# First version of a one-layer post-norm decoder (low-rank self-attention, masked cross-attention, top-2 MoE with shared expert) as a hand-synchronised five-engine pipeline

A Trainium2 kernel in raw Bass, reviewed for correctness before it was run.

## The reference

~~~python
import numpy as np
import jax
import jax.numpy as jnp
def _softmax(x, axis=-1):
    return jax.nn.softmax(x, axis=axis)
def _gelu(x):
    return jax.nn.gelu(x, approximate=True)
def _silu(x):
    return jax.nn.silu(x)
def _sigmoid(x):
    return jax.nn.sigmoid(x)
def _layernorm(x, axis=-1, eps=1e-05):
    m = jnp.mean(x, axis=axis, keepdims=True)
    v = jnp.var(x, axis=axis, keepdims=True)
    return (x - m) / jnp.sqrt(v + eps)
def _scatter_add(tgt, idx, src, axis=0):
    return tgt.at[idx].add(src)
def _segment_sum(src, seg, n):
    return jax.ops.segment_sum(src, seg, n)
kernel_name = 'mk_decoder_postln_d1_seqx_r8_298774'
def setup_inputs(seed: int=0):
    np.random.seed(seed)
    _w = jnp.asarray
    def _rec_inputs():
        import jax
        import jax.numpy as jnp
        _rk = jax.random.key(seed)
        x = -0.0002928 + 1 * jax.random.normal(jax.random.fold_in(_rk, 1), (8, 256, 128), jnp.float32)
        _lenS = 256 - jax.random.randint(jax.random.fold_in(_rk, 7), (8,), 0, max(1, 256 // 4) + 1, jnp.int32)
        _lenS2 = 64 - jax.random.randint(jax.random.fold_in(_rk, 8), (8,), 0, max(1, 64 // 4) + 1, jnp.int32)
        _ctx_1024P = jax.random.normal(jax.random.fold_in(_rk, 11), (8, 16, 128), jnp.float32)
        _ctx_1024c = jax.random.dirichlet(jax.random.fold_in(_rk, 511), 0.3 * jnp.ones((16,), jnp.float32), (8, 64))
        _ctx_1024t = jnp.einsum('bsk,bkd->bsd', _ctx_1024c, _ctx_1024P)
        _ctx_1024t = _ctx_1024t * jax.lax.rsqrt(jnp.mean(jnp.square(_ctx_1024t)) + 1e-12) * 0.953939
        ctx_1024 = -1.39393e-06 + 0.999914 * (_ctx_1024t + 0.3 * jax.random.normal(jax.random.fold_in(_rk, 611), (8, 64, 128), jnp.float32))
        _validS = jnp.arange(256)[None, :] < _lenS[:, None]
        _validS2 = jnp.arange(64)[None, :] < _lenS2[:, None]
        _causal = jnp.tril(jnp.ones((256, 256), dtype=bool))
        mask_SxS2_bk0 = jnp.logical_not(jnp.broadcast_to(_validS2[0:1, :], (256, 64)))
        return (x, ctx_1024, mask_SxS2_bk0)
    x, ctx_1024, mask_SxS2_bk0 = _rec_inputs()
    def _L0_attn_setup():
        import jax, jax.numpy as jnp
        import numpy as np
        B, S, D, H, R = (8, 128, 128, 8, 32)
        DH = D // H
        def _lowrank(xh, U, V, b):
            t = jnp.einsum('bshd,hrd->bshr', xh, V)
            return jnp.einsum('bshr,hdr->bshd', t, U) + b
        key = jax.random.key(seed)
        ks = jax.random.split(key, 10)
        p = lambda k, shape: jax.random.normal(k, shape, dtype=jnp.float32) * 0.02
        return {'x': jax.random.normal(ks[0], (B, S, D), dtype=jnp.float32), 'Uq': p(ks[1], (H, DH, R)), 'Vq': p(ks[2], (H, R, DH)), 'bq': p(ks[3], (H, DH)), 'Uk': p(ks[4], (H, DH, R)), 'Vk': p(ks[5], (H, R, DH)), 'bk': p(ks[6], (H, DH)), 'Uv': p(ks[7], (H, DH, R)), 'Vv': p(ks[8], (H, R, DH)), 'bv': p(ks[9], (H, DH))}
    _L0_attn_all = _L0_attn_setup()
    _L0_attn_in = {k: v for k, v in _L0_attn_all.items() if k in ('Uq', 'Vq', 'bq', 'Uk', 'Vk', 'bk', 'Uv', 'Vv', 'bv')}
    del _L0_attn_all
    def _L0_xattn_setup():
        import jax, jax.numpy as jnp
        import numpy as np
        D_MODEL = 128
        N_HEADS = 16
        HEAD_DIM = D_MODEL // N_HEADS
        B, SQ, SK = (2, 256, 256)
        def _split_heads(x):
            b, s, _ = x.shape
            return x.reshape(b, s, N_HEADS, HEAD_DIM).transpose(0, 2, 1, 3)
        key = jax.random.key(seed)
        ks = jax.random.split(key, 12)
        init = 0.02
        inp = {'queries': jax.random.normal(ks[0], (B, SQ, D_MODEL), jnp.float32), 'keys': jax.random.normal(ks[1], (B, SK, D_MODEL), jnp.float32), 'values': jax.random.normal(ks[2], (B, SK, D_MODEL), jnp.float32), 'Wq': jax.random.normal(ks[3], (D_MODEL, D_MODEL), jnp.float32) * init, 'bq': jnp.zeros((D_MODEL,), jnp.float32), 'Wk': jax.random.normal(ks[4], (D_MODEL, D_MODEL), jnp.float32) * init, 'bk': jnp.zeros((D_MODEL,), jnp.float32), 'Wv': jax.random.normal(ks[5], (D_MODEL, D_MODEL), jnp.float32) * init, 'bv': jnp.zeros((D_MODEL,), jnp.float32), 'Wo': jax.random.normal(ks[6], (D_MODEL, D_MODEL), jnp.float32) * init, 'bo': jnp.zeros((D_MODEL,), jnp.float32), 'mask': jnp.tril(jnp.ones((SQ, SK), dtype=bool))}
        return inp
    _L0_xattn_all = _L0_xattn_setup()
    _L0_xattn_in = {k: v for k, v in _L0_xattn_all.items() if k in ('Wq', 'bq', 'Wk', 'bk', 'Wv', 'bv', 'Wo', 'bo')}
    del _L0_xattn_all
    def _L0_ffn_setup():
        import jax, jax.numpy as jnp
        import numpy as np
        D, H, E, K, S = (128, 256, 8, 2, 1)
        B, L = (4, 256)
        key = jax.random.key(seed)
        ks = jax.random.split(key, 9)
        std = 0.02
        return {'x': jax.random.normal(ks[0], (B, L, D), dtype=jnp.float32), 'router_w': jax.random.normal(ks[1], (E, D), dtype=jnp.float32) * std, 'experts_bias': jnp.zeros((E,), dtype=jnp.float32), 'w1': jax.random.normal(ks[2], (E, D, H), dtype=jnp.float32) * std, 'w3': jax.random.normal(ks[3], (E, D, H), dtype=jnp.float32) * std, 'w2': jax.random.normal(ks[4], (E, H, D), dtype=jnp.float32) * std, 'sw1': jax.random.normal(ks[5], (S, D, H), dtype=jnp.float32) * std, 'sw3': jax.random.normal(ks[6], (S, D, H), dtype=jnp.float32) * std, 'sw2': jax.random.normal(ks[7], (S, H, D), dtype=jnp.float32) * std}
    _L0_ffn_all = _L0_ffn_setup()
    _L0_ffn_in = {k: v for k, v in _L0_ffn_all.items() if k in ('router_w', 'experts_bias', 'w1', 'w3', 'w2', 'sw1', 'sw3', 'sw2')}
    del _L0_ffn_all
    return {'x': x, 'ctx_1024': ctx_1024, 'mask_SxS2_bk0': mask_SxS2_bk0, 'L0_attn_Uq': _L0_attn_in['Uq'], 'L0_attn_Vq': _L0_attn_in['Vq'], 'L0_attn_bq': _L0_attn_in['bq'], 'L0_attn_Uk': _L0_attn_in['Uk'], 'L0_attn_Vk': _L0_attn_in['Vk'], 'L0_attn_bk': _L0_attn_in['bk'], 'L0_attn_Uv': _L0_attn_in['Uv'], 'L0_attn_Vv': _L0_attn_in['Vv'], 'L0_attn_bv': _L0_attn_in['bv'], 'L0_xattn_Wq': _L0_xattn_in['Wq'], 'L0_xattn_bq': _L0_xattn_in['bq'], 'L0_xattn_Wk': _L0_xattn_in['Wk'], 'L0_xattn_bk': _L0_xattn_in['bk'], 'L0_xattn_Wv': _L0_xattn_in['Wv'], 'L0_xattn_bv': _L0_xattn_in['bv'], 'L0_xattn_Wo': _L0_xattn_in['Wo'], 'L0_xattn_bo': _L0_xattn_in['bo'], 'L0_ffn_router_w': _L0_ffn_in['router_w'], 'L0_ffn_experts_bias': _L0_ffn_in['experts_bias'], 'L0_ffn_w1': _L0_ffn_in['w1'], 'L0_ffn_w3': _L0_ffn_in['w3'], 'L0_ffn_w2': _L0_ffn_in['w2'], 'L0_ffn_sw1': _L0_ffn_in['sw1'], 'L0_ffn_sw3': _L0_ffn_in['sw3'], 'L0_ffn_sw2': _L0_ffn_in['sw2']}
def reference(x, ctx_1024, mask_SxS2_bk0, L0_attn_Uq, L0_attn_Vq, L0_attn_bq, L0_attn_Uk, L0_attn_Vk, L0_attn_bk, L0_attn_Uv, L0_attn_Vv, L0_attn_bv, L0_xattn_Wq, L0_xattn_bq, L0_xattn_Wk, L0_xattn_bk, L0_xattn_Wv, L0_xattn_bv, L0_xattn_Wo, L0_xattn_bo, L0_ffn_router_w, L0_ffn_experts_bias, L0_ffn_w1, L0_ffn_w3, L0_ffn_w2, L0_ffn_sw1, L0_ffn_sw3, L0_ffn_sw2):
    import jax
    import jax.numpy as jnp
    def _L0_attn_ref(x, Uq, Vq, bq, Uk, Vk, bk, Uv, Vv, bv):
        import jax, jax.numpy as jnp
        import numpy as np
        B, S, D, H, R = (8, 128, 128, 8, 32)
        DH = D // H
        def _lowrank(xh, U, V, b):
            t = jnp.einsum('bshd,hrd->bshr', xh, V)
            return jnp.einsum('bshr,hdr->bshd', t, U) + b
        b_, s_, _ = x.shape
        xh = x.reshape(b_, s_, H, DH)
        q = _lowrank(xh, Uq, Vq, bq)
        k = _lowrank(xh, Uk, Vk, bk)
        v = _lowrank(xh, Uv, Vv, bv)
        scores = jnp.einsum('bqhd,bkhd->bhqk', q, k) / DH ** 0.5
        attn = jax.nn.softmax(scores, axis=-1)
        out = jnp.einsum('bhqk,bkhd->bqhd', attn, v)
        return out.reshape(b_, s_, D)
    def _L0_xattn_ref(queries, keys, values, Wq, bq, Wk, bk, Wv, bv, Wo, bo, mask):
        import jax, jax.numpy as jnp
        import numpy as np
        D_MODEL = 128
        N_HEADS = 16
        HEAD_DIM = D_MODEL // N_HEADS
        B, SQ, SK = (2, 256, 256)
        def _split_heads(x):
            b, s, _ = x.shape
            return x.reshape(b, s, N_HEADS, HEAD_DIM).transpose(0, 2, 1, 3)
        q = _split_heads(queries @ Wq + bq)
        k = _split_heads(keys @ Wk + bk)
        v = _split_heads(values @ Wv + bv)
        scale = 1.0 / np.sqrt(HEAD_DIM).astype(np.float32)
        scores = jnp.einsum('bhqd,bhkd->bhqk', q, k) * scale
        neg = jnp.finfo(scores.dtype).min
        scores = jnp.where(mask[None, None, :, :], scores, neg)
        probs = jax.nn.softmax(scores, axis=-1)
        out = jnp.einsum('bhqk,bhkd->bhqd', probs, v)
        b, h, sq, hd = out.shape
        out = out.transpose(0, 2, 1, 3).reshape(b, sq, h * hd)
        return out @ Wo + bo
    def _L0_ffn_ref(x, router_w, experts_bias, w1, w3, w2, sw1, sw3, sw2):
        import jax, jax.numpy as jnp
        import numpy as np
        D, H, E, K, S = (128, 256, 8, 2, 1)
        B, L = (4, 256)
        b, l, d = x.shape
        xf = x.reshape(-1, d)
        sg = jnp.einsum('td,sdh->tsh', xf, sw1)
        su = jnp.einsum('td,sdh->tsh', xf, sw3)
        shared_out = jnp.einsum('tsh,shd->td', jax.nn.silu(sg) * su, sw2)
        logits = xf @ router_w.T + experts_bias
        rw, sel = jax.lax.top_k(logits, K)
        rw = jax.nn.softmax(rw.astype(jnp.float32), axis=-1).astype(x.dtype)
        cw = (jax.nn.one_hot(sel, E, dtype=x.dtype) * rw[..., None]).sum(axis=1)
        g = jnp.einsum('td,edh->teh', xf, w1)
        u = jnp.einsum('td,edh->teh', xf, w3)
        eo = jax.nn.silu(g) * u
        moe_out = jnp.einsum('te,teh,ehd->td', cw, eo, w2)
        return (moe_out + shared_out).reshape(b, l, d)
    x = _layernorm(x + _L0_attn_ref(x, L0_attn_Uq, L0_attn_Vq, L0_attn_bq, L0_attn_Uk, L0_attn_Vk, L0_attn_bk, L0_attn_Uv, L0_attn_Vv, L0_attn_bv), axis=-1)
    x = _layernorm(x + _L0_xattn_ref(x, ctx_1024, ctx_1024, L0_xattn_Wq, L0_xattn_bq, L0_xattn_Wk, L0_xattn_bk, L0_xattn_Wv, L0_xattn_bv, L0_xattn_Wo, L0_xattn_bo, mask_SxS2_bk0), axis=-1)
    x = _layernorm(x + _L0_ffn_ref(x, L0_ffn_router_w, L0_ffn_experts_bias, L0_ffn_w1, L0_ffn_w3, L0_ffn_w2, L0_ffn_sw1, L0_ffn_sw3, L0_ffn_sw2), axis=-1)
    return x
_drawn_inputs = setup_inputs
def setup_inputs(seed=0):
    import zlib
    import numpy as np
    out = dict(_drawn_inputs(seed))
    spreads = {'L0_xattn_bq': (0.0, 0.8),
     'L0_xattn_bk': (0.0, 0.8),
     'L0_xattn_bv': (0.0, 0.36),
     'L0_xattn_bo': (0.0, 0.1),
     'L0_ffn_experts_bias': (0.0, 0.8)}
    factors = {'L0_attn_Uq': 8.0,
     'L0_attn_Vq': 8.0,
     'L0_attn_bq': 8.0,
     'L0_attn_Uk': 8.0,
     'L0_attn_Vk': 8.0,
     'L0_attn_Uv': 8.0,
     'L0_attn_Vv': 8.0,
     'L0_xattn_Wq': 8.0,
     'L0_xattn_Wk': 8.0,
     'L0_ffn_router_w': 8.0,
     'L0_ffn_w1': 8.0,
     'L0_ffn_w3': 8.0,
     'L0_ffn_w2': 8.0,
     'L0_ffn_sw1': 6.958,
     'L0_ffn_sw3': 6.877,
     'L0_ffn_sw2': 6.887}
    for name, (base, spread) in spreads.items():
        noise = np.random.default_rng([zlib.crc32(name.encode()), seed]).standard_normal(out[name].shape)
        drawn = base * np.exp(spread * noise) if base else spread * noise
        out[name] = jnp.asarray(drawn.astype(out[name].dtype))
    for name, factor in factors.items():
        out[name] = (out[name] * factor).astype(out[name].dtype)
    return out
~~~

## The kernel

A first version; none has passed the check yet.

The kernel runs the whole decoder layer on one core, with batches software-pipelined four deep: projections, self-attention, the cross-attention query and row maximum, then cross-attention output, each a step apart. Queries and keys are split into three bf16 parts and stacked along the contraction axis, so that one bf16 matmul gives near-fp32 scores. The mask and the negated row maximum ride along as extra contraction rows. Softmax sums come from a ones column in V, and reciprocal square roots use `pow` on GpSimd. The MoE then runs over four 512-token groups, with the shared expert as a ninth expert of weight 1.

~~~python
from contextlib import ExitStack
import concourse.bass as bass
from concourse import mybir
from concourse.alu_op_type import AluOpType as ALU
F32 = mybir.dt.float32
BF16 = mybir.dt.bfloat16
U32 = mybir.dt.uint32
U8 = mybir.dt.uint8
ACT = mybir.ActivationFunctionType
AX_X = mybir.AxisListType.X
P = 128
B, S, D = 8, 256, 128
QT = S // P
NT = B * QT
H1, DH1, R1 = 8, 16, 32
H2, DH2, SK = 16, 8, 64
PAIRS = H2 // 2
E, HF = 8, 256
CH = HF // P
GT = 512
NG = B * S // GT
NE = E + 1
EPS = 1e-5
SCALE1 = 1.0 / DH1 ** 0.5
SCALE2 = 1.0 / DH2 ** 0.5
MASKED = -(2.0 ** 100)
TERMS = [(0, 0), (0, 1), (0, 2), (1, 0), (1, 1), (2, 0)]
NTERM = len(TERMS)
K1 = NTERM * DH1
M1 = K1
K1M = K1 + 2
C2 = SK
K2 = SK + NTERM * DH2
K2M = K2 + 2
SPLIT_STEPS = 4
LN_STEPS = 9
LN_STATS = 7
FIRST_FULL, LAST_FULL = 3, B - 1
N_STEPS = B + 3
def pipeline(eng, step):
    def at(s):
        return [s - k if 0 <= s - k < B else None for k in range(4)]
    for s in range(FIRST_FULL):
        step(at(s))
    with eng.Fori(FIRST_FULL, LAST_FULL + 1) as s:
        step([s - k for k in range(4)])
    for s in range(LAST_FULL + 1, N_STEPS):
        step(at(s))
def on(b):
    return b is not None
def wait_alone(eng, sem, value, carrier):
    eng.wait_ge(sem, value)
    if not isinstance(value, int):
        eng.sem_inc(carrier, 1)
def decoder_kernel(nc, t):
    ctx = ExitStack()
    with ctx:
        def sb(name, shape, dt=F32):
            return ctx.enter_context(nc.sbuf_tensor(name, shape, dt))
        def pb(name, shape, dt=F32):
            return ctx.enter_context(nc.psum_tensor(name, shape, dt))
        def sem(name):
            return ctx.enter_context(nc.semaphore(name))
        ident = sb("ident", [P, P])
        identb = sb("identb", [P, P], BF16)
        headmask = sb("headmask", [P, 2, H1])
        lowV = sb("lowV", [P, 3, 2, DH1])
        lowU = sb("lowU", [P, 3, 2, DH1])
        wqkv = sb("wqkv", [P, 3, P])
        bqk = sb("bqk", [P, 2])
        bvB = sb("bvB", [P, P])
        boB = sb("boB", [P, P])
        wx = sb("wx", [P, 4, P])
        bx = sb("bx", [P, 3])
        ctxT = sb("ctxT", [P, B * SK])
        maskT = sb("maskT", [SK, S], U8)
        maskneg = sb("maskneg", [SK, S], BF16)
        neghalf = sb("neghalf", [P, QT])
        xT = sb("xT", [P, S])
        xres = sb("xres", [P, NT, P])
        x1 = sb("x1", [P, QT, P])
        x2 = sb("x2", [P, QT, P])
        x2T = sb("x2T", [P, B * S])
        qk32 = sb("qk32", [P, 2 * S])
        qkparts = sb("qkparts", [P, 3, 2 * S], BF16)
        qkrest = sb("qkrest", [P, 2 * S])
        q2_32 = sb("q2_32", [P, S])
        q2parts = sb("q2parts", [P, 3, S], BF16)
        q2rest = sb("q2rest", [P, S])
        k2_32, k2parts = qk32, qkparts
        qS = sb("qS", [K1M, 2, H1, S], BF16)
        kS = sb("kS", [K1M, 2, H1, S], BF16)
        q2S = sb("q2S", [K2M, H2, S], BF16)
        k2S = sb("k2S", [K2M, H2, B * SK], BF16)
        k2cur = sb("k2cur", [K2M, H2, SK], BF16)
        vaug = sb("vaug", [P, QT, H1, 32])
        v2aug = sb("v2aug", [P, B, PAIRS, 32])
        v2cur = sb("v2cur", [P, PAIRS, 32])
        probs1 = sb("probs1", [P, H1, 2 * S])
        probs2 = sb("probs2", [P, 4, 2 * S])
        bdV, bdU = (probs2[:].rearrange("p a q -> p (a q)")[:, i * 6 * P:(i + 1) * 6 * P]
                    .rearrange("p (i c d) -> p i c d", i=3, c=2) for i in range(2))
        mx1 = sb("mx1", [P, QT, H1])
        mx2 = sb("mx2", [P, QT, H2])
        mneg1 = sb("mneg1", [P, QT, 2 * H1], BF16)
        mneg2 = sb("mneg2", [P, QT, 2 * H2], BF16)
        mrow1 = sb("mrow1", [2 * H1, S], BF16)
        mrow2 = sb("mrow2", [2 * H2, S], BF16)
        o1s = sb("o1s", [P, 2, S])
        o2s = sb("o2s", [P, 2, S])
        rsum1 = sb("rsum1", [P, QT * H1])
        rsum2 = sb("rsum2", [P, QT * H2])
        att1 = sb("att1", [P, QT * H1, DH1])
        att2 = sb("att2", [P, QT * H2, DH2])
        att2T = sb("att2T", [P, S])
        y1 = sb("y1", [P, QT, P])
        y2 = sb("y2", [P, QT, P])
        st1 = sb("st1", [P, QT, 6])
        st2 = sb("st2", [P, QT, 6])
        mv1 = sb("mv1", [P, QT, 2])
        mv2 = sb("mv2", [P, QT, 2])
        ve1 = sb("ve1", [P, QT])
        ve2 = sb("ve2", [P, QT])
        rs1 = sb("rs1", [P, QT])
        rs2 = sb("rs2", [P, QT])
        x1Ts = sb("x1Ts", [P, S])
        w1 = sb("w1", [P, NE, HF])
        w3 = sb("w3", [P, NE, HF])
        w2 = sb("w2", [P, NE, CH, P])
        rwT = sb("rwT", [P, E])
        ebB = sb("ebB", [P, E])
        iotaE = sb("iotaE", [P, E])
        logits = sb("logits", [P, NT, E])
        top = sb("top", [P, NT, 8])
        topi = sb("topi", [P, NT, 8], U32)
        topf = sb("topf", [P, NT, 2])
        gap = sb("gap", [P, NT])
        rw = sb("rw", [P, NT, 2])
        den = sb("den", [P, NT])
        pick = sb("pick", [P, NT, E])
        cw = sb("cw", [P, NT, NE])
        hid, silu = probs1[:, 0:2 * CH, :], probs1[:, 2 * CH:2 * CH + 2, :]
        acc = xres
        yout = sb("yout", [P, NT, P])
        st3 = sb("st3", [P, NT, 6])
        mv3 = sb("mv3", [P, NT, 2])
        ve3 = sb("ve3", [P, NT])
        rs3 = sb("rs3", [P, NT])
        nh3 = sb("nh3", [P, NT])
        ps_max = [pb(f"ps_max{i}", [P, 512]) for i in range(2)]
        ps_exp = [pb(f"ps_exp{i}", [P, 512]) for i in range(3)]
        ps_pv = pb("ps_pv", [P, 512])
        ps_in = pb("ps_in", [P, 512])
        ps_post = pb("ps_post", [P, 512])
        dram_qk = nc.dram_tensor("qk_parts", [B, P, 3, 2 * S], BF16).ap()
        dram_q2 = nc.dram_tensor("q2_parts", [B, P, 3, S], BF16).ap()
        dram_k2 = nc.dram_tensor("k2_parts", [P, 3, B * SK], BF16).ap()
        dram_m1 = nc.dram_tensor("m1_rows", [B, 2 * H1, S], BF16).ap()
        dram_m2 = nc.dram_tensor("m2_rows", [B, 2 * H2, S], BF16).ap()
        names = """loaded_low loaded_wx loaded_x loaded_res loaded_ffn
            consts_set ones_set bd_built w_ready w_kept k2_ready k2_kept k2_split k2_out k2_stacked v2_ready v2_kept
            mask_set rows_set res_set
            qk_ready qk_kept qk_split qk_out qk_stacked v_ready v_kept
            max_ready max_done m_split mT_ready mT_kept m_out m_stacked
            sc_ready exp_done pv1_done o1_kept o1T_ready ln1 rstd1 res1 k2cur_set v2cur_set acc_set x1T_ready x1T_kept
            q2_ready q2_kept q2_split q2_out q2_stacked
            xmax_ready xmax_done m2_split m2T_ready m2T_kept m2_out m2_stacked
            xsc_ready xexp_done pv2_done o2_kept o2T_ready ln2 att2T_ready att2T_kept wo_ready rstd2
            x2T_ready x2T_kept
            lg_ready route gap_exp up_ready silu_done hid_done down_ready acc_done ln3 rstd3 stored carrier""".split()
        s = {n: sem(n) for n in names}
        block = ctx.enter_context(nc.Block())
        class Steps:
            def __init__(self, eng, name, base=0):
                self.eng, self.sem, self.base, self.k = eng, s[name], base, 0
            def inc(self, ins):
                ins.then_inc(self.sem, 1)
                self.k += 1
            def wait(self):
                wait_alone(self.eng, self.sem, self.base + self.k, s["carrier"])
            def then(self, ins):
                self.inc(ins)
                self.wait()
        def tiles_of(buf, b):
            return buf[:, bass.ds(b * QT, QT), :]
        def tokens_of(buf, b, n=S):
            return buf[:, bass.ds(b * n, n)]
        @block.sync
        def _(sp):
            def load(dst, src, name):
                sp.dma_start(dst, src).then_inc(s[name], 16)
            load(ident[:], t["ident"], "loaded_low")
            load(headmask[:], t["headmask"], "loaded_low")
            load(lowV[:], t["lowV"], "loaded_low")
            load(lowU[:], t["lowU"], "loaded_low")
            load(bqk[:], t["bqk"], "loaded_low")
            load(maskT[:], t["maskT"], "loaded_low")
            load(wx[:], t["wx"], "loaded_wx")
            load(bx[:], t["bx"], "loaded_wx")
            load(ctxT[:], t["ctxT"], "loaded_wx")
            load(xres[:], t["x"].rearrange("(n p) d -> p n d", p=P), "loaded_res")
            load(bvB[:], t["bv1"].partition_broadcast(P), "loaded_res")
            load(boB[:], t["bo"].partition_broadcast(P), "loaded_res")
            sp.wait_ge(s["k2_split"], SPLIT_STEPS)
            load(dram_k2, k2parts[:], "k2_out")
            sp.wait_ge(s["k2_out"], 16)
            sp.wait_ge(s["rows_set"], 3)
            k2v = dram_k2.rearrange("(h d) a t -> a d h t", h=H2)
            for i, (_, a) in enumerate(TERMS):
                load(k2S[C2 + i * DH2:C2 + (i + 1) * DH2, :, :], k2v[a], "k2_stacked")
            def step(b):
                if on(b[0]):
                    if on(b[1]):
                        wait_alone(sp, s["v_ready"], b[1] + 1, s["carrier"])
                    load(xT[:], t["xT"][:, bass.ds(b[0] * S, S)], "loaded_x")
                if on(b[2]):
                    wait_alone(sp, s["q2_split"], SPLIT_STEPS * (b[2] + 1), s["carrier"])
                    load(dram_q2[b[2]], q2parts[:], "q2_out")
                if on(b[1]):
                    wait_alone(sp, s["mT_kept"], b[1] + 1, s["carrier"])
                    load(dram_m1[b[1]], mrow1[:], "m_out")
                if on(b[2]):
                    wait_alone(sp, s["q2_out"], 16 * (b[2] + 1), s["carrier"])
                    if on(b[3]):
                        wait_alone(sp, s["xsc_ready"], 4 * (b[3] + 1), s["carrier"])
                    v = dram_q2[b[2]].rearrange("(h d) a t -> a d h t", h=H2)
                    for i, (a, _) in enumerate(TERMS):
                        load(q2S[C2 + i * DH2:C2 + (i + 1) * DH2, :, :], v[a], "q2_stacked")
                if on(b[1]):
                    wait_alone(sp, s["m_out"], 16 * (b[1] + 1), s["carrier"])
                    load(qS[M1:M1 + 2, b[1] % 2, :, :],
                         dram_m1[b[1]].rearrange("(a h) t -> a h t", h=H1), "m_stacked")
                if on(b[0]):
                    wait_alone(sp, s["qk_split"], SPLIT_STEPS * (b[0] + 1), s["carrier"])
                    load(dram_qk[b[0]], qkparts[:], "qk_out")
                    wait_alone(sp, s["qk_out"], 16 * (b[0] + 1), s["carrier"])
                    if not isinstance(b[0], int) or b[0] >= 2:
                        wait_alone(sp, s["sc_ready"], H1 * (b[0] - 1), s["carrier"])
                    v = dram_qk[b[0]].rearrange("(h d) a t -> a d h t", h=H1)
                    for i, (aq, ak) in enumerate(TERMS):
                        load(qS[i * DH1:(i + 1) * DH1, b[0] % 2, :, :], v[aq][:, :, 0:S], "qk_stacked")
                        load(kS[i * DH1:(i + 1) * DH1, b[0] % 2, :, :], v[ak][:, :, S:2 * S], "qk_stacked")
                if on(b[2]):
                    wait_alone(sp, s["m2T_kept"], b[2] + 1, s["carrier"])
                    load(dram_m2[b[2]], mrow2[:], "m2_out")
                    wait_alone(sp, s["m2_out"], 16 * (b[2] + 1), s["carrier"])
                    load(q2S[K2:K2 + 2, :, :],
                         dram_m2[b[2]].rearrange("(a h) t -> a h t", h=H2), "m2_stacked")
            pipeline(sp, step)
            outv = t["out"].rearrange("(n p) d -> p n d", p=P)
            for n in range(NT // 4):
                sp.wait_ge(s["ln3"], 4 + NT + 4 * (n + 1))
                load(outv[:, 4 * n:4 * n + 4, :], yout[:, 4 * n:4 * n + 4, :], "stored")
            sp.wait_ge(s["stored"], 16 * (NT // 4))
        @block.gpsimd
        def _(pool):
            g = nc.gpsimd
            g.memset(vaug[:], 0.0).then_inc(s["rows_set"], 1)
            g.memset(v2aug[:], 0.0).then_inc(s["rows_set"], 1)
            g.memset(k2S[:], 1.0).then_inc(s["rows_set"], 1)
            pool.wait_ge(s["rows_set"], 3)
            g.memset(vaug[:, :, :, DH1:DH1 + 1], 1.0).then_inc(s["rows_set"], 1)
            g.memset(neghalf[:], -0.5).then_inc(s["rows_set"], 1)
            g.memset(nh3[:], -0.5).then_inc(s["rows_set"], 1)
            g.memset(cw[:, :, E:NE], 1.0).then_inc(s["rows_set"], 1)
            for e0, e1, a, bb, c in ((0, E, "w1", "w3", "w2"), (E, NE, "sw1", "sw3", "sw2")):
                pool.dma_start(w1[:, e0:e1, :], t[a]).then_inc(s["loaded_ffn"], 16)
                pool.dma_start(w3[:, e0:e1, :], t[bb]).then_inc(s["loaded_ffn"], 16)
                pool.dma_start(w2[:, e0:e1, :, :], t[c]).then_inc(s["loaded_ffn"], 16)
            pool.dma_start(rwT[:], t["rwT"]).then_inc(s["loaded_ffn"], 16)
            pool.dma_start(ebB[:], t["ebias"].partition_broadcast(P)).then_inc(s["loaded_ffn"], 16)
            pool.dma_start(iotaE[:], t["iotaE"]).then_inc(s["loaded_ffn"], 16)
            def split(st, src, parts, rest):
                st.then(g.tensor_copy(parts[:, 0, :], src[:]))
                st.then(g.tensor_tensor(rest[:], src[:], parts[:, 0, :], ALU.subtract))
                st.then(g.tensor_copy(parts[:, 1, :], rest[:]))
                st.then(g.tensor_tensor(parts[:, 2, :], rest[:], parts[:, 1, :], ALU.subtract))
            pool.wait_ge(s["k2_kept"], 1)
            split(Steps(pool, "k2_split"), k2_32, k2parts, qkrest)
            pool.wait_ge(s["mask_set"], 2)
            pool.wait_ge(s["v2_kept"], 4)
            pool.wait_ge(s["ones_set"], 3)
            pool.wait_ge(s["k2_stacked"], 16 * NTERM)
            pool.wait_ge(s["loaded_res"], 48)
            g.tensor_tensor(xres[:], xres[:], bvB[:].unsqueeze(1).to_broadcast([P, NT, P]),
                            ALU.add).then_inc(s["res_set"], 1)
            def rstd(ln, name, b, mv, ve, rs):
                wait_alone(pool, s[ln], LN_STEPS * b + LN_STATS, s["carrier"])
                st = Steps(pool, name, 2 * b)
                st.then(g.tensor_scalar(ve[:], mv[:, :, 1], EPS, None, ALU.add))
                st.inc(g.tensor_tensor(rs[:], ve[:], neghalf[:], ALU.pow))
            def step(b):
                if on(b[3]):
                    wait_alone(pool, s["pv2_done"], 2 * b[3], s["carrier"])
                    g.tensor_copy(k2cur[:], k2S[:, :, bass.ds(b[3] * SK, SK)]).then_inc(s["k2cur_set"], 1)
                    g.tensor_copy(v2cur[:], v2aug[:, b[3], :, :]).then_inc(s["v2cur_set"], 1)
                if on(b[2]):
                    rstd("ln1", "rstd1", b[2], mv1, ve1, rs1)
                    wait_alone(pool, s["ln1"], LN_STEPS * (b[2] + 1), s["carrier"])
                    g.tensor_tensor(tiles_of(xres, b[2]), x1[:],
                                    boB[:].unsqueeze(1).to_broadcast([P, QT, P]), ALU.add).then_inc(s["res1"], 1)
                    wait_alone(pool, s["q2_kept"], b[2] + 1, s["carrier"])
                    wait_alone(pool, s["q2_out"], 16 * b[2], s["carrier"])
                    split(Steps(pool, "q2_split", SPLIT_STEPS * b[2]), q2_32, q2parts, q2rest)
                if on(b[0]):
                    wait_alone(pool, s["qk_kept"], b[0] + 1, s["carrier"])
                    wait_alone(pool, s["qk_out"], 16 * b[0], s["carrier"])
                    split(Steps(pool, "qk_split", SPLIT_STEPS * b[0]), qk32, qkparts, qkrest)
                if on(b[3]):
                    rstd("ln2", "rstd2", b[3], mv2, ve2, rs2)
                    wait_alone(pool, s["ln2"], LN_STEPS * (b[3] + 1), s["carrier"])
                    g.tensor_copy(tiles_of(acc, b[3]), x2[:]).then_inc(s["acc_set"], 1)
            pipeline(pool, step)
            pool.wait_ge(s["ln3"], 4 + NT)
            st = Steps(pool, "rstd3")
            st.then(g.tensor_scalar(ve3[:], mv3[:, :, 1], EPS, None, ALU.add))
            st.inc(g.tensor_tensor(rs3[:], ve3[:], nh3[:], ALU.pow))
        @block.tensor
        def _(pe):
            mm = nc.tensor.matmul
            tr = nc.tensor.transpose
            pe.wait_ge(s["bd_built"], 12)
            for i in range(3):
                for c in range(2):
                    m = mm(ps_in[:, i * P:(i + 1) * P], bdV[:, i, c, :], bdU[:, i, c, :], start=c == 0, stop=c == 1)
            m.then_inc(s["w_ready"], 1)
            pe.wait_ge(s["loaded_wx"], 48)
            mm(ps_post[:], wx[:, 1, :], ctxT[:], start=True, stop=True).then_inc(s["k2_ready"], 1)
            for b in range(B):
                for a in range(2):
                    m = mm(ps_exp[b // 4][64 * a:64 * a + 64, (b % 4) * P:(b % 4 + 1) * P],
                           ctxT[:, b * SK:(b + 1) * SK], wx[:, 2, :], start=True, stop=True,
                           tile_position=(0, 64 * a))
            m.then_inc(s["v2_ready"], 1)
            pe.wait_ge(s["w_kept"], 1)
            pe.wait_ge(s["k2_kept"], 1)
            pe.wait_ge(s["v2_kept"], 4)
            pe.wait_ge(s["mask_set"], 2)
            pe.wait_ge(s["ones_set"], 3)
            pe.wait_ge(s["rows_set"], 7)
            pe.wait_ge(s["k2_stacked"], 16 * NTERM)
            def max_tile(b, i):
                if i >= 2:
                    pe.wait_ge(s["max_done"], H1 * b + i - 1)
                qt, hp = divmod(i, H1 // 2)
                for j in range(2):
                    h = 2 * hp + j
                    m = mm(ps_max[i % 2][:, j * S:(j + 1) * S], qS[0:K1, b % 2, h, qt * P:(qt + 1) * P],
                           kS[0:K1, b % 2, h, :], start=True, stop=True)
                m.then_inc(s["max_ready"], 1)
            def score_tile(b, h):
                if h >= 3:
                    pe.wait_ge(s["exp_done"], H1 * b + h - 2)
                for kt in range(QT):
                    m = mm(ps_exp[(4 + h) % 3][:, kt * S:(kt + 1) * S], kS[:, b % 2, h, kt * P:(kt + 1) * P],
                           qS[:, b % 2, h, :], start=True, stop=True)
                m.then_inc(s["sc_ready"], 1)
            def pv_group(b, g):
                pe.wait_ge(s["exp_done"], H1 * b + 4 * g + 4)
                for kt in range(QT):
                    for j in range(4):
                        h = 4 * g + j
                        m = mm(ps_pv[32 * j:32 * j + 32, g * S:(g + 1) * S], vaug[:, kt, h, :],
                               probs1[:, h, kt * S:(kt + 1) * S], start=kt == 0, stop=kt == QT - 1,
                               tile_position=(0, 32 * j))
                m.then_inc(s["pv1_done"], 1)
            def xscore_tile(b, i):
                if i == 0:
                    pe.wait_ge(s["k2cur_set"], b + 1)
                if i == 3:
                    pe.wait_ge(s["xexp_done"], 4 * b + 1)
                for pr in range(2):
                    for a in range(2):
                        h = 4 * i + 2 * pr + a
                        m = mm(ps_exp[i % 3][64 * a:64 * a + 64, pr * S:(pr + 1) * S],
                               k2cur[:, h, :], q2S[:, h, :], start=True, stop=True,
                               tile_position=(0, 64 * a))
                m.then_inc(s["xsc_ready"], 1)
            def xpv_group(b, g):
                pe.wait_ge(s["v2cur_set"], b + 1)
                pe.wait_ge(s["xexp_done"], 4 * b + 2 * g + 2)
                for j in range(4):
                    pr = 4 * g + j
                    m = mm(ps_pv[32 * j:32 * j + 32, g * S:(g + 1) * S], v2cur[:, pr, :],
                           probs2[:, pr // 2, (pr % 2) * S:(pr % 2 + 1) * S], start=True, stop=True,
                           tile_position=(0, 32 * j))
                m.then_inc(s["pv2_done"], 1)
            def xmax_tile(b, i):
                if i >= 2:
                    pe.wait_ge(s["xmax_done"], 4 * b + i - 1)
                qt, hh = divmod(i, 2)
                for j in range(8):
                    h = 8 * hh + j
                    m = mm(ps_max[i % 2][:, j * SK:(j + 1) * SK], q2S[0:K2, h, qt * P:(qt + 1) * P],
                           k2S[0:K2, h, bass.ds(b * SK, SK)], start=True, stop=True)
                m.then_inc(s["xmax_ready"], 1)
            def transpose_heads(b, src, name):
                for qt in range(QT):
                    for g in range(2):
                        c = (qt * 2 + g) * P
                        m = tr(ps_post[:, c:c + P], src[:, g, qt * P:(qt + 1) * P], ident[:])
                m.then_inc(s[name], 1)
            def step(b):
                b0, b1, b2, b3 = b
                if on(b1):
                    pe.wait_ge(s["qk_kept"], b1 + 1)
                    for qt in range(QT):
                        m = mm(ps_in[:, qt * P:(qt + 1) * P], xT[:, qt * P:(qt + 1) * P], wqkv[:, 2, :],
                               start=True, stop=True)
                    m.then_inc(s["v_ready"], 1)
                    pe.wait_ge(s["qk_stacked"], 16 * 2 * NTERM * (b1 + 1))
                    if on(b2) and (not isinstance(b2, int) or b2 >= 1):
                        pe.wait_ge(s["m2T_kept"], b2)
                    max_tile(b1, 0)
                    max_tile(b1, 1)
                if on(b2):
                    pe.wait_ge(s["o1_kept"], b2 + 1)
                    if on(b3):
                        pe.wait_ge(s["x2T_kept"], b3)
                    transpose_heads(b2, o1s, "o1T_ready")
                if on(b1):
                    for i in range(2, 6):
                        max_tile(b1, i)
                if on(b2):
                    pe.wait_ge(s["ln1"], LN_STEPS * (b2 + 1))
                    for qt in range(QT):
                        m = tr(ps_post[:, qt * P:(qt + 1) * P], x1[:, qt, :], ident[:])
                    m.then_inc(s["x1T_ready"], 1)
                if on(b1):
                    max_tile(b1, 6)
                    max_tile(b1, 7)
                if on(b2):
                    pe.wait_ge(s["x1T_kept"], b2 + 1)
                    mm(ps_post[:, S:2 * S], wx[:, 0, :], x1Ts[:], start=True, stop=True).then_inc(s["q2_ready"], 1)
                if on(b1):
                    pe.wait_ge(s["m_split"], 2 * (b1 + 1))
                    for qt in range(QT):
                        m = tr(ps_max[0].bitcast(BF16)[0:2 * H1, qt * P:(qt + 1) * P], mneg1[:, qt, :], identb[:])
                    m.then_inc(s["mT_ready"], 1)
                if on(b0):
                    if on(b1):
                        pe.wait_ge(s["v_kept"], b1 + 1)
                    pe.wait_ge(s["loaded_x"], 16 * (b0 + 1))
                    for i in range(2):
                        m = mm(ps_in[:, i * S:(i + 1) * S], wqkv[:, i, :], xT[:], start=True, stop=True)
                    m.then_inc(s["qk_ready"], 1)
                if on(b3):
                    pe.wait_ge(s["m2_stacked"], 16 * (b3 + 1))
                    for i in range(3):
                        xscore_tile(b3, i)
                if on(b3):
                    xscore_tile(b3, 3)
                    xpv_group(b3, 0)
                    xpv_group(b3, 1)
                if on(b1):
                    pe.wait_ge(s["m_stacked"], 16 * (b1 + 1))
                    score_tile(b1, 0)
                    score_tile(b1, 1)
                if on(b3):
                    pe.wait_ge(s["o2_kept"], b3 + 1)
                    if on(b2):
                        pe.wait_ge(s["q2_kept"], b2 + 1)
                    transpose_heads(b3, o2s, "o2T_ready")
                if on(b1):
                    for h in range(2, 5):
                        score_tile(b1, h)
                if on(b3):
                    pe.wait_ge(s["ln2"], LN_STEPS * b3 + 2)
                    for qt in range(QT):
                        m = tr(ps_post[:, qt * P:(qt + 1) * P],
                               att2[:, qt * H2:(qt + 1) * H2, :].rearrange("p h d -> p (h d)"), ident[:])
                    m.then_inc(s["att2T_ready"], 1)
                if on(b1):
                    score_tile(b1, 5)
                    pe.wait_ge(s["v_kept"], b1 + 1)
                    pv_group(b1, 0)
                if on(b3):
                    pe.wait_ge(s["att2T_kept"], b3 + 1)
                    for qt in range(QT):
                        m = mm(ps_post[:, S + qt * P:S + (qt + 1) * P], att2T[:, qt * P:(qt + 1) * P], wx[:, 3, :],
                               start=True, stop=True)
                    m.then_inc(s["wo_ready"], 1)
                if on(b1):
                    score_tile(b1, 6)
                    score_tile(b1, 7)
                    pv_group(b1, 1)
                if on(b2):
                    if on(b1):
                        pe.wait_ge(s["mT_kept"], b1 + 1)
                    pe.wait_ge(s["q2_stacked"], 16 * NTERM * (b2 + 1))
                    for i in range(4):
                        xmax_tile(b2, i)
                    pe.wait_ge(s["m2_split"], 2 * (b2 + 1))
                    for qt in range(QT):
                        m = tr(ps_max[0].bitcast(BF16)[0:2 * H2, qt * P:(qt + 1) * P], mneg2[:, qt, :], identb[:])
                    m.then_inc(s["m2T_ready"], 1)
                if on(b3):
                    pe.wait_ge(s["ln2"], LN_STEPS * (b3 + 1))
                    for qt in range(QT):
                        m = tr(ps_post[:, qt * P:(qt + 1) * P], x2[:, qt, :], ident[:])
                    m.then_inc(s["x2T_ready"], 1)
            pipeline(pe, step)
            pe.wait_ge(s["x2T_kept"], B)
            pe.wait_ge(s["loaded_ffn"], 16 * 9)
            for n in range(NT):
                m = mm(ps_in[:, n * E:(n + 1) * E], x2T[:, n * P:(n + 1) * P], rwT[:], start=True, stop=True)
            m.then_inc(s["lg_ready"], 1)
            up = [(ps_exp[0], ps_exp[1]), (ps_exp[2], ps_pv)]
            down = [ps_max[0], ps_max[1]]
            def up_unit(g, u):
                gate, lin = up[u % 2]
                if not (isinstance(g, int) and u < 2):
                    pe.wait_ge(s["hid_done"], g * NE * CH + u - 1)
                e, c = divmod(u, CH)
                x = x2T[:, bass.ds(g * GT, GT)]
                mm(gate[:], w1[:, e, c * P:(c + 1) * P], x, start=True, stop=True)
                mm(lin[:], w3[:, e, c * P:(c + 1) * P], x, start=True, stop=True).then_inc(s["up_ready"], 1)
            def down_unit(g, e):
                n = g * NE + e
                pe.wait_ge(s["hid_done"], (n + 1) * CH)
                if not (isinstance(g, int) and e < 2):
                    pe.wait_ge(s["acc_done"], n - 1)
                for q in range(GT // P):
                    for c in range(CH):
                        m = mm(down[e % 2][:, q * P:(q + 1) * P], hid[:, (e % 2) * CH + c, q * P:(q + 1) * P],
                               w2[:, e, c, :], start=c == 0, stop=c == CH - 1)
                m.then_inc(s["down_ready"], 1)
            def group(g):
                for e in range(NE):
                    for c in range(CH):
                        up_unit(g, e * CH + c)
                    if e >= 1:
                        down_unit(g, e - 1)
                down_unit(g, NE - 1)
            group(0)
            with pe.Fori(1, NG) as g:
                group(g)
        @block.scalar
        def _(act):
            a = nc.scalar.activation
            def copy(out, in_, name, bias=None):
                if bias is None:
                    a(out, in_, ACT.Copy).then_inc(s[name], 1)
                else:
                    a(out, in_, ACT.Identity, bias=bias).then_inc(s[name], 1)
            act.wait_ge(s["w_ready"], 1)
            copy(wqkv[:].rearrange("p i d -> p (i d)"), ps_in[:, 0:3 * P], "w_kept")
            act.wait_ge(s["k2_ready"], 1)
            copy(k2_32[:], ps_post[:], "k2_kept", bx[:, 1:2])
            def exp1(b, h):
                act.wait_ge(s["sc_ready"], H1 * b + h + 1)
                a(probs1[:, h, :], ps_exp[(4 + h) % 3][:], ACT.Exp, scale=SCALE1).then_inc(s["exp_done"], 1)
            def step(b):
                b0, b1, b2, b3 = b
                if on(b2):
                    act.wait_ge(s["x1T_ready"], b2 + 1)
                    copy(x1Ts[:], ps_post[:, 0:S], "x1T_kept")
                    act.wait_ge(s["q2_ready"], b2 + 1)
                    act.wait_ge(s["q2_split"], SPLIT_STEPS * b2)
                    copy(q2_32[:], ps_post[:, S:2 * S], "q2_kept", bx[:, 0:1])
                if on(b1):
                    act.wait_ge(s["mT_ready"], b1 + 1)
                    act.wait_ge(s["m_out"], 16 * b1)
                    copy(mrow1[:], ps_max[0].bitcast(BF16)[0:2 * H1, 0:S], "mT_kept")
                if on(b0):
                    act.wait_ge(s["qk_ready"], b0 + 1)
                    act.wait_ge(s["qk_split"], SPLIT_STEPS * b0)
                    a(qk32[:, 0:S], ps_in[:, 0:S], ACT.Identity, bias=bqk[:, 0:1])
                    a(qk32[:, S:2 * S], ps_in[:, S:2 * S], ACT.Identity, bias=bqk[:, 1:2]).then_inc(s["qk_kept"], 1)
                if on(b3):
                    for i in range(4):
                        act.wait_ge(s["xsc_ready"], 4 * b3 + i + 1)
                        a(probs2[:, i, :], ps_exp[i % 3][:], ACT.Exp, scale=SCALE2).then_inc(s["xexp_done"], 1)
                    act.wait_ge(s["pv2_done"], 2 * (b3 + 1))
                    copy(o2s[:].rearrange("p g q -> p (g q)"), ps_pv[:], "o2_kept")
                if on(b1):
                    for h in range(5):
                        exp1(b1, h)
                if on(b3):
                    act.wait_ge(s["att2T_ready"], b3 + 1)
                    copy(att2T[:], ps_post[:, 0:S], "att2T_kept", bx[:, 2:3])
                if on(b1):
                    for h in range(5, H1):
                        exp1(b1, h)
                    act.wait_ge(s["pv1_done"], 2 * (b1 + 1))
                    copy(o1s[:].rearrange("p g q -> p (g q)"), ps_pv[:], "o1_kept")
                if on(b2):
                    act.wait_ge(s["m2T_ready"], b2 + 1)
                    act.wait_ge(s["m2_out"], 16 * b2)
                    copy(mrow2[:], ps_max[0].bitcast(BF16)[0:2 * H2, 0:S], "m2T_kept")
                if on(b3):
                    act.wait_ge(s["x2T_ready"], b3 + 1)
                    copy(tokens_of(x2T, b3), ps_post[:, 0:S], "x2T_kept")
            pipeline(act, step)
            act.wait_ge(s["route"], 2 * NT + 2)
            a(rw[:, :, 1], gap[:], ACT.Exp).then_inc(s["gap_exp"], 1)
            gates = [ps_exp[0], ps_exp[2]]
            def silus(g):
                for u in range(NE * CH):
                    act.wait_ge(s["up_ready"], g * NE * CH + u + 1)
                    if not (isinstance(g, int) and u < 2):
                        act.wait_ge(s["hid_done"], g * NE * CH + u - 1)
                    a(silu[:, u % 2, :], gates[u % 2][:], ACT.Silu).then_inc(s["silu_done"], 1)
            silus(0)
            with act.Fori(1, NG) as g:
                silus(g)
        @block.vector
        def _(dve):
            v = nc.vector
            dve.wait_ge(s["loaded_low"], 96)
            for i in range(3):
                for c in range(2):
                    mask = headmask[:, c, :].unsqueeze(2).to_broadcast([P, H1, DH1])
                    for dst, src in ((bdV, lowV), (bdU, lowU)):
                        v.tensor_tensor(dst[:, i, c, :].rearrange("p (h d) -> p h d", h=H1),
                                        src[:, i, c, :].unsqueeze(1).to_broadcast([P, H1, DH1]), mask,
                                        ALU.mult).then_inc(s["bd_built"], 1)
            v.tensor_copy(identb[:], ident[:]).then_inc(s["consts_set"], 1)
            v.tensor_scalar(maskneg[:], maskT[:], 0.0, MASKED, ALU.is_equal, ALU.mult).then_inc(s["consts_set"], 1)
            dve.wait_ge(s["consts_set"], 2)
            v.tensor_copy(q2S[0:SK, :, :], maskneg[:].unsqueeze(1).to_broadcast([SK, H2, S]))\
                .then_inc(s["mask_set"], 1)
            dve.wait_ge(s["rows_set"], 7)
            v.tensor_copy(k2S[0:SK, :, :].rearrange("p h (b k) -> p (h b) k", b=B),
                          identb[0:SK, 0:SK].unsqueeze(1).to_broadcast([SK, H2 * B, SK])).then_inc(s["mask_set"], 1)
            v.memset(kS[M1:M1 + 2, :, :, :], 1.0).then_inc(s["ones_set"], 1)
            v.memset(v2aug[0:64, :, :, DH2:DH2 + 1], 1.0).then_inc(s["ones_set"], 1)
            v.memset(v2aug[64:P, :, :, 16 + DH2:17 + DH2], 1.0).then_inc(s["ones_set"], 1)
            dve.wait_ge(s["v2_ready"], 1)
            for half in range(2):
                for a in range(2):
                    src = ps_exp[half][64 * a:64 * a + 64, :].rearrange("p (n a d) -> p n a d", a=2, d=DH2)
                    dst = v2aug[64 * a:64 * a + 64, 4 * half:4 * half + 4, :, 16 * a:16 * a + DH2]
                    v.tensor_copy(dst.rearrange("p b r d -> p (b r) d"), src[:, :, a, :]).then_inc(s["v2_kept"], 1)
            def max_tile(b, i):
                dve.wait_ge(s["max_ready"], H1 * b + i + 1)
                qt, hp = divmod(i, H1 // 2)
                v.tensor_reduce(mx1[:, qt, 2 * hp:2 * hp + 2], ps_max[i % 2][:].rearrange("p (h k) -> p h k", h=2),
                                AX_X, ALU.max).then_inc(s["max_done"], 1)
            def split_max(name, b, mx, mneg, n):
                st = Steps(dve, name, 2 * b)
                st.then(v.tensor_scalar(mneg[:, :, 0:n], mx[:], -1.0, None, ALU.mult))
                st.inc(v.scalar_tensor_tensor(mneg[:, :, n:2 * n], mx[:], -1.0, mneg[:, :, 0:n],
                                              ALU.mult, ALU.subtract))
            def normalise(st, rsum, att, d, w):
                pv = ps_post[:].rearrange("p (n w) -> p n w", w=w)
                n = rsum.shape[1]
                st.then(v.reciprocal(rsum[:], pv[:, :, d]))
                st.then(v.tensor_tensor(att[:], pv[:, :, 0:d], rsum[:].unsqueeze(2).to_broadcast([P, n, d]), ALU.mult))
            def statistics(st, y, stt, mv):
                for qt in range(QT):
                    st.inc(v.bn_stats(stt[:, qt, :], y[:, qt, :]))
                st.wait()
                for qt in range(QT):
                    st.inc(v.bn_aggr(mv[:, qt, :], stt[:, qt, :]))
            def apply_norm(st, x, b, y, mv, rs):
                for qt in range(QT):
                    st.inc(v.tensor_scalar(x[:, qt, :], y[:, qt, :], mv[:, qt, 0:1], rs[:, qt:qt + 1],
                                           ALU.subtract, ALU.mult))
            def step(b):
                b0, b1, b2, b3 = b
                if on(b1):
                    max_tile(b1, 0)
                    max_tile(b1, 1)
                if on(b2):
                    ln1 = Steps(dve, "ln1", LN_STEPS * b2)
                    dve.wait_ge(s["o1T_ready"], b2 + 1)
                    normalise(ln1, rsum1, att1, DH1, 32)
                    if isinstance(b2, int) and b2 == 0:
                        dve.wait_ge(s["res_set"], 1)
                    ln1.then(v.tensor_tensor(y1[:], att1[:].rearrange("p (q h) d -> p q (h d)", q=QT),
                                             tiles_of(xres, b2), ALU.add))
                    statistics(ln1, y1, st1, mv1)
                if on(b1):
                    for i in range(2, 4):
                        max_tile(b1, i)
                if on(b2):
                    dve.wait_ge(s["rstd1"], 2 * (b2 + 1))
                    apply_norm(ln1, x1, b2, y1, mv1, rs1)
                if on(b1):
                    for i in range(4, 8):
                        max_tile(b1, i)
                    dve.wait_ge(s["max_done"], H1 * (b1 + 1))
                    split_max("m_split", b1, mx1, mneg1, H1)
                if on(b1):
                    dve.wait_ge(s["v_ready"], b1 + 1)
                    v.tensor_copy(vaug[:, :, :, 0:DH1].rearrange("p q h d -> p (q h) d"),
                                  ps_in[:, 0:S].rearrange("p (n d) -> p n d", d=DH1)).then_inc(s["v_kept"], 1)
                if on(b3):
                    ln2 = Steps(dve, "ln2", LN_STEPS * b3)
                    dve.wait_ge(s["o2T_ready"], b3 + 1)
                    normalise(ln2, rsum2, att2, DH2, 16)
                    dve.wait_ge(s["wo_ready"], b3 + 1)
                    dve.wait_ge(s["res1"], b3 + 1)
                    ln2.then(v.tensor_tensor(y2[:], ps_post[:, S:2 * S].rearrange("p (q d) -> p q d", q=QT),
                                             tiles_of(xres, b3), ALU.add))
                    statistics(ln2, y2, st2, mv2)
                if on(b2):
                    for i in range(4):
                        dve.wait_ge(s["xmax_ready"], 4 * b2 + i + 1)
                        qt, hh = divmod(i, 2)
                        v.tensor_reduce(mx2[:, qt, 8 * hh:8 * hh + 8],
                                        ps_max[i % 2][:].rearrange("p (h k) -> p h k", h=8),
                                        AX_X, ALU.max).then_inc(s["xmax_done"], 1)
                    dve.wait_ge(s["xmax_done"], 4 * (b2 + 1))
                    split_max("m2_split", b2, mx2, mneg2, H2)
                if on(b3):
                    dve.wait_ge(s["rstd2"], 2 * (b3 + 1))
                    apply_norm(ln2, x2, b3, y2, mv2, rs2)
            pipeline(dve, step)
            dve.wait_ge(s["lg_ready"], 1)
            r = Steps(dve, "route")
            r.then(v.tensor_tensor(logits[:], ps_in[:, 0:NT * E].rearrange("p (n e) -> p n e", e=E),
                                   ebB[:].unsqueeze(1).to_broadcast([P, NT, E]), ALU.add))
            for n in range(NT):
                r.inc(v.max(top[:, n, :], logits[:, n, :]))
            r.wait()
            for n in range(NT):
                r.inc(v.max_index(topi[:, n, :], top[:, n, :], logits[:, n, :]))
            r.inc(v.tensor_tensor(gap[:], top[:, :, 1], top[:, :, 0], ALU.subtract))
            r.wait()
            r.inc(v.tensor_copy(topf[:], topi[:, :, 0:2]))
            dve.wait_ge(s["gap_exp"], 1)
            r.then(v.tensor_scalar(den[:], rw[:, :, 1], 1.0, None, ALU.add))
            r.then(v.reciprocal(rw[:, :, 0], den[:]))
            r.then(v.tensor_tensor(rw[:, :, 1], rw[:, :, 1], rw[:, :, 0], ALU.mult))
            for k, dst in ((0, cw[:, :, 0:E]), (1, pick[:])):
                r.then(v.tensor_tensor(dst, iotaE[:].unsqueeze(1).to_broadcast([P, NT, E]),
                                       topf[:, :, k:k + 1].to_broadcast([P, NT, E]), ALU.is_equal))
                r.then(v.tensor_tensor(dst, dst, rw[:, :, k:k + 1].to_broadcast([P, NT, E]), ALU.mult))
            r.then(v.tensor_tensor(cw[:, :, 0:E], cw[:, :, 0:E], pick[:], ALU.add))
            lins = [ps_exp[1], ps_pv]
            down = [ps_max[0], ps_max[1]]
            def accumulate(g, e):
                dve.wait_ge(s["down_ready"], g * NE + e + 1)
                if not (isinstance(g, int) and e == 0):
                    dve.wait_ge(s["acc_done"], g * NE + e)
                for q in range(GT // P):
                    n = g * (GT // P) + q
                    m = v.scalar_tensor_tensor(acc[:, n, :], down[e % 2][:, q * P:(q + 1) * P], cw[:, n, e:e + 1],
                                               acc[:, n, :], ALU.mult, ALU.add)
                m.then_inc(s["acc_done"], 1)
            def products(g):
                for e in range(NE):
                    if not (isinstance(g, int) and e < 2):
                        dve.wait_ge(s["down_ready"], g * NE + e - 1)
                    for c in range(CH):
                        dve.wait_ge(s["silu_done"], (g * NE + e) * CH + c + 1)
                        v.tensor_tensor(hid[:, (e % 2) * CH + c, :], silu[:, c, :], lins[c][:], ALU.mult)\
                            .then_inc(s["hid_done"], 1)
                    if e >= 1:
                        accumulate(g, e - 1)
                accumulate(g, NE - 1)
            dve.wait_ge(s["acc_set"], B)
            products(0)
            with dve.Fori(1, NG) as g:
                products(g)
            dve.wait_ge(s["acc_done"], NE * NG)
            ln3 = Steps(dve, "ln3")
            for n in range(NT):
                m = v.bn_stats(st3[:, n, :], acc[:, n, :])
                if n % 4 == 3:
                    ln3.inc(m)
            ln3.wait()
            for n in range(NT):
                ln3.inc(v.bn_aggr(mv3[:, n, :], st3[:, n, :]))
            dve.wait_ge(s["rstd3"], 2)
            for n in range(NT):
                ln3.inc(v.tensor_scalar(yout[:, n, :], acc[:, n, :], mv3[:, n, 0:1], rs3[:, n:n + 1],
                                        ALU.subtract, ALU.mult))
def kernel(**inputs):
    import numpy as np
    import concourse.bacc as bacc
    from concourse.bass_utils import run_bass_kernel_spmd
    i = {k: np.asarray(v) for k, v in inputs.items()}
    c = np.ascontiguousarray
    f = np.float32
    def rows(w):
        return w.reshape(2, P, DH1).transpose(1, 0, 2)
    a = {}
    x = i["x"].reshape(B * S, D)
    a["x"] = c(x)
    a["xT"] = c(x.T)
    a["lowV"] = c(np.stack([rows(i["L0_attn_V" + n]) for n in "qkv"], axis=1))
    a["lowU"] = c(np.stack([rows(i["L0_attn_U" + n].transpose(0, 2, 1)) for n in "qkv"], axis=1))
    a["bqk"] = c(np.stack([i["L0_attn_bq"].reshape(D), i["L0_attn_bk"].reshape(D)], axis=1))
    a["bv1"] = c(i["L0_attn_bv"].reshape(D))
    a["wx"] = c(np.stack([i["L0_xattn_W" + n] for n in "qkvo"], axis=1))
    a["bx"] = c(np.stack([i["L0_xattn_b" + n] for n in "qkv"], axis=1))
    a["bo"] = c(i["L0_xattn_bo"])
    a["ctxT"] = c(i["ctx_1024"].reshape(B * SK, D).T)
    a["maskT"] = c(i["mask_SxS2_bk0"].T).view(np.uint8)
    a["rwT"] = c(i["L0_ffn_router_w"].T)
    a["ebias"] = c(i["L0_ffn_experts_bias"])
    for n, src in (("w1", "w1"), ("w3", "w3"), ("sw1", "sw1"), ("sw3", "sw3")):
        a[n] = c(i["L0_ffn_" + src].transpose(1, 0, 2))
    for n in ("w2", "sw2"):
        w = i["L0_ffn_" + n]
        a[n] = c(w.reshape(w.shape[0], CH, P, D).transpose(2, 0, 1, 3))
    a["ident"] = np.eye(P, dtype=f)
    hm = np.zeros((P, 2, H1), f)
    for p in range(P):
        for ch in range(2):
            hm[p, ch, (ch * P + p) // R1] = 1
    a["headmask"] = hm
    a["iotaE"] = np.tile(np.arange(E, dtype=f), (P, 1))
    nc = bacc.Bacc("TRN2", target_bir_lowering=False, num_devices=1)
    t = {n: nc.dram_tensor("in_" + n, v.shape, mybir.dt.from_np(v.dtype), kind="ExternalInput").ap()
         for n, v in a.items()}
    t["out"] = nc.dram_tensor("out", [B * S, D], F32, kind="ExternalOutput").ap()
    decoder_kernel(nc, t)
    r = run_bass_kernel_spmd(nc, [{"in_" + n: v for n, v in a.items()}], core_ids=[0])
    return r.results[0]["out"].reshape(B, S, D)
~~~

## The check

The check is the build for the chip, then a run in the instruction-level simulator with its race detector on. The run must end, and the outputs must be finite and agree with the reference within bounds. The ways it can end:

A. it passes
B. a data race: two accesses to the same memory (SBUF, PSUM or DRAM) that nothing orders, a PSUM bank conflict among them
C. a semaphore race: a wait that different increments can meet, or an increment or clear that is not ordered with a wait and can change what the wait sees
D. deadlock or hang: instructions wait on each other for ever, whether the build finds the cycle, the simulator stops, or the run times out
E. NaN or inf turns up in an output or on the way
F. wrong values: finite, but they differ from the reference by more than the check allows
G. a read of memory that was never written or still holds another tile's data, or an access out of bounds
H. the build refuses the kernel: no space, an operand or instruction that the hardware rules do not allow, or a check of the builder such as low-precision accumulation
I. the chip stops the program with an error

## The review, before the run

**Space.** The eight PSUM tensors of [128, 512] fp32 fill exactly eight banks. SBUF adds up to about 170 KiB per partition, and 83 semaphores are named. All three fit.

**PSUM reuse in the pipeline.**
- `ps_max`: tile i waits for `max_done` of tile i-2. The bf16 transpose waits for `m_split`. `xmax_tile` 0 waits for `mT_kept`, and the next step's tile 0 waits for `m2T_kept`, or at step 2 is ordered through `m_stacked`.
- `ps_exp`: cross tiles use banks 0,1,2,0 and self tiles use `(4 + h) % 3`, that is 1,2,0 and so on. The hand-over is closed by `xexp_done >= 4b+4` in `xpv_group` and by `o1_kept` at the next step.
- `ps_post`: each of its seven uses per step waits for the previous reader. At step 10 no `x2T_kept` wait is made, but `o2_kept` comes later in ScalarE program order than that copy.
- `ps_in`: the QK and V uses alternate under `qk_kept` and `v_kept`.
- `pv_group` interleaves four accumulation groups in one bank. Each has its own 32-partition quadrant, so under the Trainium skill's PSUM page one group's start does not clear another's bits.

**SBUF reuse.**
- `qS`/`kS` have two slots, and `sc_ready >= H1*(b0-1)` frees a slot before restacking.
- `q2S` is restacked only after `xsc_ready >= 4*(b3+1)`.
- `xT` waits for `v_ready`. `qkparts` waits for `qk_out`, and its initial k2 use is closed by `k2_stacked`.
- `bdV`/`bdU` inside `probs2` and `hid`/`silu` inside `probs1` are ordered through the PE.
- `x1` is overwritten after `rstd1`. The earlier GpSimd read of it (`res1`) is ordered only by GpSimd program order.

**Counts.**
- An `ln1` trip is 2+1+2+2+2 = 9, with statistics complete at 7. `route` reaches 1+16+16+1 = 34 = `2 * NT + 2`.
- `qk_stacked` rises 192 per batch. The next set cannot start before the PE has seen the previous total, because `qk_ready` follows that wait. `m_out`, `q2_out` and `loaded_x` have one DMA in flight each.
- `ln3` is 4+16+16, and the output store waits match.

**Deadlock.** The step order was walked on all five engines. The tight chain is q2 stacking, which waits for `xsc_ready`, followed by `m_stacked` on the same queue. Cross scores need neither, so it closes. Prologue steps 0–2 and epilogue steps 8–10 also close.

**FFN.** NE = 9 is odd, so `down[0]` serves e=8 of one group and then e=0 of the next. The PE's `acc_done >= n-1` does not cover that reuse. What does is `hid_done >= (n+1)*CH`: those products follow `accumulate(g, NE - 1)` in VectorE program order. `hid` itself is covered by that accumulate's `down_ready` wait. This place depends on in-order completion, as do the ScalarE pair writing `qk32` and the last-of-four increments.

**Layouts.**
- Block-diagonal `bdV.T @ bdU` gives the per-head V-then-U product.
- Self-attention output index is `qt*8 + 4g + j`, and cross-attention index is `qt*16 + 8g + 2j + a`. Both match the divisions in `normalise`.
- Biases bv and bo are added after normalised softmax, which is valid.
- Later partition starts on compute operands are 32, 64 or 96. The odd starts occur only on DMAs.

**Numerics.** Six bf16 products keep scores near fp32. A wholly masked row gives -2^100 + 2^100 = 0 and a uniform softmax, provided the large terms absorb the scores in summation order. Rows 112–113 of `k2S` stay 1.0. No read of unwritten memory was found.

**Least trust.** First is acceptance by the builder: `pow` in a GpSimd `tensor_tensor`, `ps_max[0].bitcast(BF16)`, runtime `b % 2` operand addresses, and fp32 column tiling. Second is the `down[0]` reuse, if the detector does not credit program order.

A 54%, B 11%, C 3%, D 4%, E 3%, F 7%, G 3%, H 14%, I 1%

Forecast: A

## The result

The version passed the check.

## Why

The outcome shown is one pass with no runs that leave parts out. What follows is traced from code.

**`down[0]` across groups.** NE is 9, so expert 8 of one group and expert 0 of the next share `down[0]`. At g=1, e=0, n is 9. `pe.wait_ge(s["acc_done"], n - 1)` asks for 8, which accumulate index 7 already gives; index 8 may still be reading the bank. What closes it is `pe.wait_ge(s["hid_done"], (n + 1) * CH)`, here 20. Group 0 gives 18. The other two come from products that VectorE issues after `accumulate(g, NE - 1)`. Had that last accumulate been moved below the next group's first products, the PE could have overwritten sums still being read.

**`hid` across groups.** The same parity applies. At g=1, e=0 the product waits for `down_ready` of 8, while the last reader of that half of `hid` is down index 8. The preceding accumulate waits for `g * NE + e + 1`, which is 9, so VectorE has already passed the needed point.

**`ps_exp` hand-over.** Cross tiles take banks 0, 1, 2, 0, and self tiles start at bank 1. Before any self tile, `xpv_group(b3, 1)` waits for `xexp_done` of 4b+4. Before the next step's cross tiles, `pv_group(b1, 1)` waits for `exp_done` of 8b+8. Dropping the first wait would let a self-score matmul land on a bank still being exponentiated; the second hand-over is also closed by the `o1_kept` wait at the next step.

**`ps_max` at the ends.** At step 9 there is no b1, so `mT_kept` is not waited for. The bank's last reader is step 8's `m2T_kept` copy. The PE waits for `x2T_kept` of 6 at step 9, and ScalarE issues that copy after the `m2T_kept` copy of step 8.

**DRAM round trips.** Each store is waited for in full before the reload, as in `wait_alone(sp, s["qk_out"], 16 * (b[0] + 1), s["carrier"])`. Twelve stacking DMAs share `qk_stacked`, and the PE waits for the whole 192 per batch. The next set needs `qk_ready` from a PE instruction after that wait, so increments of two batches cannot mix.

**Deadlock.** In SP's step, the `xsc_ready` wait and the q2 stacking stand before the m stacking. In PE's step the cross scores stand before the `m_stacked` wait. The cross scores' own wait on SP is for `m2_stacked` of the previous step, and the `loaded_x` wait ahead of them is met by SP's first load of the step, so SP is released first. Swapping the PE's cross scores with its self scores would close a cycle from step 3 on.

**Numbers.** The two parts of the negated maximum ride in rows 112–113 of `q2S`, against rows of `k2S` that stay 1.0. A small error in the split maximum is common to a query's numerator and its ones-column sum, so it cancels. Masked keys carry -2^100 through the identity rows.

**Not settled.** The margin to the bounds is not shown. Whether the drawn mask ever masks a whole row is not shown, so the conditional argument for that case is not shown to have been exercised. Nor does the pass say which of several redundant orders the detector relied on.

## On a chip

The pass leaves open the error of the real activation tables behind `ACT.Exp` and `ACT.Silu`: the Trainium skill's "ScalarE: Activation LUTs" page measures `exp` up to 165 ULP off over inputs in [1,2), and nothing shown says whether the simulator reproduces that. No run on a chip is shown, so acceptance and timing there are not run.

## The review in hindsight

The forecast was right. One step behind it was the FFN count: the review saw that `acc_done >= n-1` does not protect `down[0]` when NE is odd, then went on to find the wait that does, `hid_done >= (n+1)*CH`, instead of calling a race. It closed `hid` the same way, through the accumulate's `down_ready` wait. The deadlock paragraph likewise named the tight SP chain and the reason it closes.

The 14% on H was spread over `pow` on GpSimd, the bf16 bitcast of PSUM, runtime `b % 2` addresses and fp32 column tiling. The code could not settle these; the pass shows the builder takes them as used here.

One point can be closed earlier than the review says. For `ps_exp` the review credits `o1_kept` at the next step for the self-to-cross hand-over, while the `exp_done` wait inside `pv_group(b1, 1)` already closes it at the end of the same step. The order the review names is valid too.

## What to carry to other kernels

When a double-buffered loop has an odd trip count, check the buffer index across the outer-loop boundary with real numbers: a wait for "two back" then no longer means the same buffer. If that wait falls short, look for a later instruction of the reading compute engine whose increment the writer also waits for, and keep that program order when rearranging; DMAs on one queue need not complete in order, so this does not carry over to them in general. In a pipeline with a prologue and epilogue, repeat the check for steps where a conditional wait is skipped.
